# A change to a kernel

A Trainium2 kernel in raw Bass. Each change is traced through the code before it is run; then its result is given, and at the end why.

## The inputs

From the reference program:

~~~python
kernel_name = 'mk_flamingo_gated_d1_seqx_r4_f23f47'
~~~

The reference program's inputs, by name, type and shape:

~~~text
x: float32 [32, 112, 256]
ctx_1024: float32 [32, 375, 256]
g_xattn: float32 [1]
g_ffn: float32 [1]
L0_xattn_Wq: float32 [256, 256]
L0_xattn_bq: float32 [256]
L0_xattn_Wk: float32 [256, 256]
L0_xattn_bk: float32 [256]
L0_xattn_Wv: float32 [256, 256]
L0_xattn_bv: float32 [256]
L0_xattn_Wo: float32 [256, 256]
L0_xattn_bo: float32 [256]
L0_ffn_r1_w: float32 [128, 262]
L0_ffn_r1_b: float32 [128]
L0_ffn_r2_w: float32 [32, 128]
L0_ffn_w_up: float32 [32, 1024, 256]
L0_ffn_w_down: float32 [32, 256, 512]
L0_ffn_a_up: float32 [16, 256, 256]
L0_ffn_a_down: float32 [16, 256, 128]
~~~

## The kernel

This version passes the check below. Parts that the changes do not touch are left out, as marked.

~~~python
from contextlib import ExitStack
import numpy as np
import concourse.bass as bass
from concourse import mybir
F32 = mybir.dt.float32
BF16 = mybir.dt.bfloat16
I32 = mybir.dt.int32
ALU = mybir.AluOpType
ACT = mybir.ActivationFunctionType
X = mybir.AxisListType.X
NB, T, C = 32, 112, 256
NH, DH = 16, 16
WINDOW = 128
assert T <= WINDOW
GB = 4
NG = NB // GB
NT = GB * T
HU = 4
NU = NH // HU
GU = GB * NU
# ... lines 21 to 26 stand in the diff
ROW = C + NE
FIND = 8
FINDS = -(-CAP // FIND)
PAD = FIND * FINDS
HALF = PAD // 2
WAKE = 8
assert HALF % FIND == 0 and HC <= HALF
NCH, CHB = 4, NB // 4
GROUP_OF = (4, 4, 8, 16)
LISTS = len(GROUP_OF)
FIRST_OF = [sum(GROUP_OF[:g]) for g in range(LISTS + 1)]
assert FIRST_OF[LISTS] == NE
LCH = [128 // n for n in GROUP_OF]
LT = [NB // n * T for n in LCH]
LIST_BANKS = (3, 6, 7, 2)
LAST_ROUNDS = {11: (0,), 12: (1,), 13: (2, 3)}
RANKS, FOUND_AHEAD = 4, 5
LIST_PARTS = RANKS + FINDS + 1
LIST_STEPS = {
    1: [(e, k) for e in (0, 1) for k in (2, 2, 3, 3, 4, 4, 4)],
    2: [(1, 4), (2, 4), (2, 4), (3, 2), (3, 3)] + [(3, 4)] * 4 + [(e, k) for e in (4, 5) for k in (2, 3, 3, 4, 4, 4, 4)],
    3: [(6, 4), (7, 4), (8, 4), (8, 4)] + [(e, k) for e in range(9, 13) for k in (2, 3, 4, 4, 4)]}
BASES_IN, PLACED_IN = {2: 2, 7: 3}, {2: 1, 6: 2, 14: 3}
LISTED = 16
STARTED = {1: RANKS + FOUND_AHEAD, 2: 0, 3: 0}
LIST_AT = [(at, g, STARTED[g] + n) for g, steps in LIST_STEPS.items() for n, at in enumerate(steps)]
assert all(STARTED[g] + len(steps) >= LIST_PARTS for g, steps in LIST_STEPS.items())
# ... lines 54 to 59 left out
ABOVE, NOWHERE = float(2 << DBITS), float(3 << DBITS - 1)
KE = INTER // 128
KD = KE + 1
WE_COLS = 2 * 2 * INTER + KE * C
WA_COLS = 2 * 2 * AINTER + C
SCALE = 0.05
TAB = {}
_at = 0
for _name, _n in (("ident", 128), ("cos", T), ("sin", T), ("causal", T), ("parity", 2),
                  ("rev", NE), ("chunk", 128), ("seek", PAD), ("spare", 2), ("share", 1)):
    TAB[_name] = slice(_at, _at + _n)
    _at += _n
TAB_COLS = _at
TAB_FIRST = TAB["parity"].stop
def table():
    t = np.zeros((128, TAB_COLS), np.float32)
    t[:, TAB["ident"]] = np.eye(128)
    half = DH // 2
    freq = (1.0 / 10000.0 ** (np.arange(half, dtype=np.float32) / half)).astype(np.float32)
    ang = np.arange(T, dtype=np.float32)[None, :] * freq[:, None]
    row = np.arange(128)
    t[:, TAB["cos"]] = np.cos(ang)[row % half]
    t[:, TAB["sin"]] = np.sin(ang)[row % half] * np.where(row % DH < half, -1.0, 1.0)[:, None]
    q = np.arange(T)
    t[:T, TAB["causal"]] = np.where(q[None, :] > q[:, None], -1e30, 0.0)
    t[:, TAB["rev"]] = 1 - np.arange(NE) / NE
# ... lines 86 to 92 stand in the diff
BOUND_COLS = (CANDS + 1) * ROUNDS + CANDS + 1
SRT_COLS = BOUND_COLS + 4 * ROUNDS
def search_table():
    t = np.zeros((128, SRT_COLS), np.float32)
    for r, step in enumerate(STEPS_OF):
        t[:, r * (CANDS + 1):r * (CANDS + 1) + CANDS] = -step
        t[:, BOUND_COLS + 4 * r:BOUND_COLS + 4 * r + 4] = [0.5 - 3 * step, 0.5 - 2 * step, step - 0.5, 2 * step - 0.5]
    return t
LAYOUTS = sorted(set(GROUP_OF))
LAY, LAY_COLS = {}, 0
for _n in LAYOUTS:
    LAY[_n] = (slice(LAY_COLS, LAY_COLS + _n), slice(LAY_COLS + _n, LAY_COLS + _n + 1))
    LAY_COLS += _n + 1
PARTS_OF = [n // NCH for n in LCH]
REGROUP = sum(PARTS_OF)
WAY = {"regroup": [sum(PARTS_OF[:g]) for g in range(LISTS)], "spread": REGROUP,
       "chunk": {n: REGROUP + LISTS + 2 * i for i, n in enumerate(LAYOUTS)},
       "before": {n: REGROUP + LISTS + 2 * i + 1 for i, n in enumerate(LAYOUTS)}}
WAYS = REGROUP + LISTS + 2 * len(LAYOUTS)
def lists_table():
    t = np.zeros((128, LAY_COLS), np.float32)
    row = np.arange(128)
    for n in LAYOUTS:
        t[:, LAY[n][0]] = (row[:, None] % n) == np.arange(n)[None, :]
        t[:, LAY[n][1]] = (row // n * (NB // (128 // n) * T) - TOKENS)[:, None]
    return t
def ways_table():
    t = np.zeros((128, WAYS, 128), np.float16)
    row = np.arange(128)
    for g, n in enumerate(GROUP_OF):
        chunk, expert = row // n, FIRST_OF[g] + row % n
        for h in range(PARTS_OF[g]):
            t[:, WAY["regroup"][g] + h] = (row[:, None] == chunk // PARTS_OF[g] * NE + expert) & (chunk % PARTS_OF[g] == h)
        t[:, WAY["spread"] + g] = row[:, None] == expert
    for n in LAYOUTS:
        t[:, WAY["chunk"][n]] = row[:, None] % n == row[None, :] % n
        t[:, WAY["before"][n]] = t[:, WAY["chunk"][n]] * (row[:, None] // n < row[None, :] // n)
# ... lines 130 to 135 left out
        self.sem = sem
    def __call__(self, eng):
        eng.sem_inc(self.sem, 1)
class Chain:
    def __init__(self, eng, sem):
        self.eng, self.sem, self.base, self.n = eng, sem, 0, 0
# ... lines 142 to 150 left out
    def leave(self, trips):
        assert self.n == self.per_trip, (self.sem, self.n, self.per_trip)
# ... lines 153 to 173 left out
EARLY_ROWS = (slice(0, 16), slice(16, 24), slice(24, 28))
# ... lines 175 to 179 left out
HIDDEN_ROWS, HIDDEN_BANK = 11, 1
TABLES = 13
SETUP = 2
def at_step(s, lag, front, own, prev):
    found = []
    for kind, items in enumerate(KINDS):
        items = FRONT_FIRST if kind == 0 and not own else items
        for n, (when, what, j) in enumerate(items):
            when += lag
            if kind == 0:
                assert when < STEPS
# ... lines 191 to 199 left out
BS, BO, BM = (0, 1, 2, 3), 4, (5, 6, 7)
BANKS_FIRST = {("K", 0): BM[0], ("K", 1): BM[1], ("V", 0): BM[2], ("X", 0): BS[2], ("X", 1): BS[3],
# ... lines 202 to 212 left out
def program(nc, d, ctx):
    def sb(name, shape, dt=F32):
        return ctx.enter_context(nc.sbuf_tensor(name, shape, dt))
    def sem(name):
        return ctx.enter_context(nc.semaphore(name))
    tab = sb("tab", [128, TAB_COLS])
    ident = tab[:, TAB["ident"]]
    wts = sb("wts", [T, NB, NE])
    hpre = sb("hpre", [HID, TOKENS])
    we = [[sb(f"we{s}{j}", [128, WE_COLS]) for j in range(2)] for s in range(2)]
# ... lines 223 to 225 left out
    r2t = sb("r2t", [HID, NE])
# ... lines 227 to 229 left out
    needed, same, half = sb("needed", [128, CANDS + 1], F16)[:], sb("same", [128, 128], F16)[:], sb("half", [128, 128], F16)[:]
# ... lines 231 to 235 left out
    banks += [ctx.enter_context(nc.psum_tensor(f"bank{i}", [128, 512], F32)) for i in range(4, 8)]
    ARENA = 25440
    arena = sb("arena", [128, ARENA])
    used = [0]
    def take(parts, shape, dt=F32):
        n = int(np.prod(shape))
        words = n if dt in (F32, I32) else (n + 1) // 2
        a = arena[:, used[0]:used[0] + words]
        used[0] += words
        assert used[0] <= ARENA, used[0]
        a = a if dt == F32 else a.bitcast(dt)
        names = "abcd"[:len(shape)]
        if len(shape) > 1:
            a = a.rearrange(f"p ({' '.join(names)}) -> p {' '.join(names)}", **dict(zip(names, shape)))
        return a[0:parts]
    wq, wk, wv = (take(128, [2, C]) for _ in range(3))
    ctxt = [take(128, [2, NT]) for _ in range(2)]
    xin = take(T, [GB, C])
    xn = take(T, [GB, C])
    xnt = take(128, [2, NT])
    proj = [take(128, [NT]) for _ in range(2)]
    prot = [take(128, [NT]) for _ in range(2)]
    assert NG % 2 == 0
    qt = [take(128, [2, NT])]
    kt = [take(128, [2, NT])]
    free_early = used[0]
    qt.append(take(128, [2, NT]))
    kt.append(take(128, [2, NT]))
# ... lines 264 to 270 stand in the diff
    mv1, mv2, mv3 = (take(T, [GB, 2]) for _ in range(3))
    rs1, rs2, tmp4 = (take(T, [GB]) for _ in range(3))
    bns = take(T, [GB, 6])
    kz = [take(128, [2, 2, T]) for _ in range(2)]
    vx = [take(T, [GB * NH // 2, 4, DH]) for _ in range(2)]
    nmx = [take(T, [2, HU]) for _ in range(2)]
    pr = [take(T, [HU, T]) for _ in range(2)]
    prt = [take(T, [HU, T]) for _ in range(4)]
    den = [take(T, [NH]) for _ in range(2)]
    rden, rdenx = take(T, [NH]), take(T, [C])
# ... lines 281 to 289 stand in the diff
    used[0] = 0
    prb, w0, w1 = (take(T, [NB, NE]) for _ in range(3))
    top8, key8 = (take(T, [NB, 8]) for _ in range(2))
    sc = take(T, [CHB, NCH, NE])
    sc_flat = sc.rearrange("p j c e -> p (j c e)")
    col = [take(T, [NB]) for _ in range(4)]
    assert used[0] <= free_early
    se = take(128, [CHB * T])
    digit_bits = [take(128, [CHB * T], I32) for _ in range(DIGITS)]
    digit = [take(128, [CHB * T], F16) for _ in range(DIGITS)]
    live = [digit[0]] + [take(128, [CHB * T], F16) for _ in range(DIGITS - 1)]
    over = take(128, [CHB * T], F16)
    junk = [take(128, [CHB * T], F16) for _ in range(CANDS)]
    reached, scalar_cand = take(128, [CANDS + 1]), take(128, [2])
    cnt = take(128, [4], F16)
    found = take(128, [DIGITS])
    lay = take(128, [LAY_COLS])
    ways = take(128, [WAYS, 128], F16)
    bound, low = take(128, [2], F16), [take(128, [1]) for _ in range(2)]
    bound_of = take(128, [LISTS, 2])
    kept = [None] + [take(128, [LT[g]], F16) for g in range(1, LISTS)]
    ranks = [take(128, [max(LT)], BF16) for _ in range(4)]
    bases = take(128, [LISTS, 2])
    at = [take(128, [PAD], I32).bitcast(mybir.dt.uint32) for _ in range(LISTS)]
    row_id = [take(128, [PAD]) for _ in range(LISTS)]
    ones = take(128, [T])
    used[0] = 0
    xr = [take(HC, [2, ROW]) for _ in range(4)]
    xet = [take(128, [2, CAP]) for _ in range(2)]
    th = [take(128, [CAP]) for _ in range(2)]
    gs = [take(128, [CAP]) for _ in range(2)]
    hh = [take(128, [KD, CAP]) for _ in range(2)]
    yt = [take(128, [2, CAP]) for _ in range(2)]
    yr = [take(HC, [2, C]) for _ in range(2)]
    fill = hpre[0:HC, 0:2 * ROW].rearrange("p (s c) -> p s c", s=2)
    zero = hpre[0:HC, 0:2 * C].rearrange("p (s c) -> p s c", s=2)
# ... lines 326 to 331 stand in the diff
    s_xin = sem("x_in")
    s_ctx = [sem("ctx_in0"), sem("ctx_in1")]
    s_mv1, s_rs1, s_xn, s_xnt = sem("mean1"), sem("rstd1"), sem("xn_ready"), sem("xnt_ready")
    s_xb = sem("bias_added")
    s_m = [sem("front_written"), sem("out_written"), sem("route_written")]
    s_mf = [sem("front_read"), sem("out_read"), sem("route_read")]
    s_proj, s_rot, s_rope, s_kz, s_v = (sem(n) for n in ("proj_ready", "rotated", "roped", "kz_ready", "v_ready"))
    s_s, s_mx, s_exp, s_ptr = sem("scores_ready"), sem("max_ready"), sem("exp_ready"), sem("probs_turned")
    s_pte = [sem("prt_even"), sem("prt_odd")]
    s_pv, s_rden, s_rdx, s_rt, s_rdent, s_att, s_x1 = (sem(n) for n in (
        "pv_done", "rden_ready", "rden_spread", "rden_turned", "rden_kept", "att_ready", "x1_ready"))
    s_ln2, s_rs2, s_mv3, s_st, s_xout, s_xfc = (sem(n) for n in (
        "ln2_stats", "rstd2", "xf_stats", "stats_ready", "x1_stored", "xf_kept"))
    s_mean, s_size, s_zc = sem("xf_mean"), sem("xf_sizes"), sem("zeros_counted")
    s_xft, s_ln2a = sem("xft_ready"), sem("xf_ready")
    s_dve, s_pool = sem("vector_chain"), sem("pool_chain")
    x_rows = d["x"].rearrange("(n p) c -> p n c", p=T)
    o_rows = d["out"][0:TOKENS, :].rearrange("(n p) c -> p n c", p=T)
    t_rows = d["rows"][0:TOKENS, :].rearrange("(n p) c -> p n c", p=T)
    block = ctx.enter_context(nc.Block())
    plain = Plain(sem("waits_carried"))
    GV = {}
    for s, per in ((s_mv1, 1), (s_rs1, 1), (s_xn, 1), (s_xb, 1), (s_xnt, 2), (s_proj, 4), (s_rot, 4),
                   (s_rope, 4), (s_kz, GB), (s_v, 2), (s_s, GU), (s_mx, GU // 2), (s_exp, GU), (s_ptr, GU),
                   (s_pte[0], GU // 2), (s_pte[1], GU // 2), (s_pv, GU // 2), (s_att, GB),
                   (s_rden, GB), (s_rdx, GB), (s_rt, GB), (s_rdent, GB), (s_x1, GB), (s_ln2, 1), (s_ln2a, 1), (s_mean, 1), (s_size, 1), (s_zc, 1), (s_rs2, 1), (s_mv3, 1), (s_st, 1),
                   (s_xft, 3), (s_xout, 16), (s_xfc, 16)):
# ... lines 359 to 381 left out
    def keep_warm(times, weights, data, bank=BS[0]):
        for _ in range(times):
            nc.tensor.matmul(banks[bank][0:T, 0:NT], weights, data, start=True, stop=True)
# ... lines 385 to 390 left out
    def load_expert(e, j):
        for i in range(PIECES):
            cols = slice(i * PIECE, (i + 1) * PIECE)
            nc.sync.dma_start(we[j // 2][j % 2][:, cols], d["w_experts"][e][:, cols]).then_inc(w_sem[j], 16)
# ... lines 395 to 412 left out
    assert EARLY_ROWS[-1].stop == EARLY
    LATE = slice(EARLY, NB)
    def bound_at(r):
        at = r * (CANDS + 1) + CANDS
        return srt[:, at:at + 1]
    def ahead(r, first, n):
        at = BOUND_COLS + 4 * r + first
        return srt[:, at:at + n]
    def routing_scalar(act):
        def shifted_exp(rows, count):
            act.wait_ge(s_sub, count)
            nc.scalar.activation(w0[:, rows, :], w0[:, rows, :], ACT.Exp).then_inc(s_e, 1)
# ... lines 425 to 441 left out
    def logits(pe, rows, bank, start=0):
        for b in range(rows.start, rows.stop):
            pe.wait_ge(s_mf[2], FIRST[2] + len(ROUTE) * (b // GB + 1))
            at = start + (b - rows.start) * NE
# ... lines 446 to 448 left out
    def routing_tensor(pe):
        logits(pe, LATE, BS[0])
        for j in range(CHB):
            if j % GB == 0:
                pe.wait_ge(s_scr, j // GB + 1)
            last = nc.tensor.transpose(banks[2 + j // GB][:, (j % GB) * T:(j % GB + 1) * T],
                                       sc_flat[:, j * 128:(j + 1) * 128], ident[0:T, 0:T])
# ... lines 456 to 481 left out
        for h in range(2):
            if h == 1:
                pe.wait_ge(s_wake, 1)
                keep_warm(3, ident[0:T, 0:T], tab[0:T, 0:NT])
# ... lines 486 to 495 left out
        nc.tensor.matmul(out, ways[:, WAY["before"][n], :], counts[:, g, 1:3], start=True, stop=False)
# ... lines 497 to 499 left out
    def shift_logits(dve, link, rows, bank, count, start=0):
        n = rows.stop - rows.start
        dve.wait_ge(s_lg, count)
        lg = banks[bank][0:T, start:start + n * NE].rearrange("p (b e) -> p b e", e=NE)
        link(nc.vector.tensor_reduce(col[0][:, rows], lg, X, ALU.max))
        link(nc.vector.tensor_tensor(w0[:, rows, :], lg, over_e(col[0][:, rows]), ALU.subtract))
        dve.sem_inc(s_sub, 1)
    def choose(dve, link, rows, part, count):
        n = rows.stop - rows.start
        c = [a[:, rows] for a in col]
        p, u, v = (a[:, rows, :] for a in (prb, w0, w1))
        second = lambda a: over_e(a[:, rows, 1])
# ... lines 512 to 517 left out
        elif part in (2, 6):
            values, out = (prb, top8) if part == 2 else (w0, key8)
            for b in range(rows.start, rows.stop):
# ... lines 521 to 524 left out
        elif part == 4:
            link(nc.vector.scalar_tensor_tensor(u, v, 0.0, over_b(tab[0:T, TAB["rev"]], n), ALU.is_ge, ALU.mult))
# ... lines 527 to 530 left out
        elif part == 8:
            for b in range(rows.start, rows.stop, min(n, CHB)):
                at = slice(b, b + min(n, CHB))
# ... lines 534 to 537 left out
    def token_weights(link, part):
# ... lines 539 to 544 left out
        else:
            chunk = part - 3
            at = slice(chunk * CHB, (chunk + 1) * CHB)
            nc.vector.tensor_tensor(wts[:, at, :], sc[:, :, chunk, :], over_e(col[3][:, at]), ALU.mult).then_inc(s_wts, 1)
    def search_setup(link):
# ... lines 550 to 552 left out
        nc.vector.tensor_copy(same, tab[:, TAB["chunk"]])
        nc.vector.tensor_scalar(half, tab[:, TAB["chunk"]], 0.5, None, ALU.mult)
        for g in range(LISTS):
            nc.vector.tensor_copy(place[g][:, LT[g]:], tab[:, TAB["seek"]])
        link(nc.vector.tensor_scalar(shift, tab[:, TAB["seek"]], -1.0, None, ALU.add))
    def routing_vector(dve, link):
# ... lines 559 to 563 left out
        def take_digit(k, h):
            half_of = slice(h * GB * T, (h + 1) * GB * T)
# ... lines 566 to 568 left out
        def to_float(k, h):
            half_of = slice(h * GB * T, (h + 1) * GB * T)
# ... lines 571 to 626 left out
        for i in range(FINDS):
            last = find(0, i)
            if (i + 1) * FIND == HALF:
                link(last)
                list_rows(dve, link, 0, slice(0, HALF))
# ... lines 632 to 637 left out
        list_rows(dve, link, 0, slice(HALF, PAD))
# ... lines 639 to 642 left out
    def list_part(dve, link, g, part, digits=None, sums=None):
# ... lines 644 to 666 left out
        elif part == RANKS + FINDS:
            list_rows(dve, link, g, slice(0, PAD))
# ... lines 669 to 671 left out
    def list_rows(dve, link, g, some):
        row = row_id[g][:, some]
        link(nc.vector.scalar_tensor_tensor(row, at[g][:, some], lay[:, LAY[GROUP_OF[g]][1]], shift[:, some], ALU.add, ALU.subtract))
        link(nc.vector.scalar_tensor_tensor(row, at[g][:, some], float(LT[g]), row, ALU.is_lt, ALU.mult))
        dve.sem_inc(s_found, 1)
    def list_slots(dve, g, h, rows):
        dve.wait_ge(s_placed, h + 1 if g == 0 else 2 * g + 2)
        return nc.vector.tensor_scalar(slot_row[:, h, FIRST_OF[g]:FIRST_OF[g + 1]], rows, tab[0:HC, TAB["spare"]][:, h:h + 1], None,
# ... lines 680 to 692 left out
    def experts_pool(pool):
# ... lines 694 to 696 left out
        def fetch(e, h):
            nc.gpsimd.indirect_dma_start(xr[e % 4][:, h, :], None, d["rows"], bass.IndirectOffsetOnAxis(
                ap=slot_row[:, h, e:e + 1], axis=0)).then_inc(s_xr[e % 4], 16)
        def add(e):
# ... lines 701 to 704 left out
            for h in range(2):
                if e == NE - 1 and h == 1:
                    pool.wait_ge(s_yr, NE + 1)
                nc.gpsimd.indirect_dma_start(d["out"], bass.IndirectOffsetOnAxis(
                    ap=slot_row[:, h, e:e + 1], axis=0), yr[e % 2][:, h, :], None,
# ... lines 710 to 724 left out
    def experts_scalar(act):
# ... lines 726 to 728 left out
        def expert(e, j, last):
            for k in range(KD):
# ... lines 731 to 733 left out
                nc.scalar.activation(th[m % 2], banks[m % 4][:, 0:CAP], ACT.Tanh, scale=0.5).then_inc(s_th, 1)
# ... lines 735 to 747 left out
    def experts_vector(dve, link):
        def turned(e, j, halves=False):
            dve.wait_ge(s_yw, e + 1)
            wait(dve, s_added, 32 * (e - 1))
            for h in range(2):
                last = nc.vector.tensor_scalar(yr[j % 2][:, h, :], banks[7][0:HC, h * C:(h + 1) * C],
                                               xr[j][:, h, bass.ds(C + e, 1)], None, ALU.mult)
                if halves or h == 1:
# ... lines 756 to 787 left out
    def experts_tensor(pe):
        def turn_rows(e, j, loads):
            pe.wait_ge(s_xr[j], 32 * loads)
            wait(pe, s_xet, e)
            for c in range(2):
                for h in range(2):
                    last = nc.tensor.transpose(banks[4][:, c * CAP + h * HC:c * CAP + (h + 1) * HC],
                                               xr[j][:, h, c * 128:(c + 1) * 128], ident[0:HC, 0:HC])
            last.then_inc(s_xrt, 1)
        def up(e, j, k):
            n, m = KD * e + k, KD * j + k
            wait(pe, s_hh, n - 3)
            w, width, at = (we[j // 2][j % 2], INTER, k * 128) if k < KE else (wa[j // 2], AINTER, 0)
# ... lines 801 to 806 left out
        def down(e, j, k):
# ... lines 808 to 810 left out
            w, col0 = (we[j // 2][j % 2], 4 * INTER + k * C) if k < KE else (wa[j // 2], 4 * AINTER)
# ... lines 812 to 816 left out
        def turn_back(e, j):
# ... lines 818 to 821 left out
            for h in range(2):
                for o in range(2):
                    last = nc.tensor.transpose(banks[7][0:HC, h * C + o * 128:h * C + (o + 1) * 128],
                                               yt[j % 2][:, o, h * HC:(h + 1) * HC], ident)
# ... lines 826 to 857 left out
        keep_warm(1, ident[0:T, 0:T], tab[0:T, 0:NT])
        list_bases(pe, 1, banks[7][:, 0:2])
        keep_warm(3, ident[0:T, 0:T], tab[0:T, 0:NT])
# ... lines 861 to 868 left out
    def _(sp):
# ... lines 870 to 873 left out
        for dst, name in ((wo, "wo"), (r1t, "r1t"), (r1s, "r1s"), (r1b, "r1b"), (r2t[:], "r2t")):
            nc.sync.dma_start(dst, d[name]).then_inc(s_const, 16)
        def fill_slots():
            sp.wait_ge(s_filled, 1)
            nc.sync.dma_start(d["rows"][TOKENS:TOKENS + CAP, :].rearrange("(s p) c -> p s c", p=HC),
# ... lines 879 to 881 left out
        def group(g, par, front, own, prev, _=1):
# ... lines 883 to 889 left out
                plain(sp)
                wait(sp, s_xb, g + 1)
                plain(sp)
                nc.sync.dma_start(xin, x_rows[:, bass.ds(GB * (g + 1), GB), :]).then_inc(s_xin, 16)
                if not prev:
                    fill_slots()
                    load_pair(0, 0)
                    nc.sync.dma_start(srt, d["search"]).then_inc(s_dig, 16)
            if prev:
                wait(sp, s_x1, GB * g)
                plain(sp)
                nc.sync.dma_start(o_rows[:, bass.ds(GB * (g - 1), GB), :], x1[1 - par]).then_inc(s_xout, 16)
            if prev:
                wait(sp, s_ln2a, g)
                plain(sp)
                nc.sync.dma_start(t_rows[:, bass.ds(GB * (g - 1), GB), 0:C], xf).then_inc(s_xfc, 16)
        sp.sem_inc(s_xfc, 1)
        groups(nc.sync.Fori, group)
        attention_done(sp)
        nc.sync.dma_start(lay, d["lists"]).then_inc(s_lay, 16)
        nc.sync.dma_start(ways, d["ways"]).then_inc(s_lay, 16)
        load_pair(1, 1)
        sp.wait_ge(s_wts, NCH)
        nc.sync.dma_start(t_rows[:, :, C:C + NE], wts[:]).then_inc(s_wout, 16)
        experts_sync(sp)
    @block.gpsimd
# ... lines 916 to 921 stand in the diff
            wait(pool, s_mv1, n + 1)
            plain(pool)
            link(nc.gpsimd.tensor_scalar(tmp4, mv1[:, :, 1], 1e-5, None, ALU.add))
            signal(pool, nc.gpsimd.tensor_tensor(rs1, tmp4, half_pow[:, 0:4], ALU.pow), s_rs1, n + 1)
        def add_bias(n, par):
            wait(pool, s_xin, 16 * (n + 1))
            pool.wait_ge(s_gate, 3)
            wait(pool, s_ln2a, n - 1)
            wait(pool, s_xout, 16 * (n - 1))
            for b in range(GB):
                last = nc.gpsimd.tensor_tensor(x1[par][:, b, :], xin[:, b, :], gbo, ALU.add)
            signal(pool, last, s_xb, n + 1)
        def rope(n, par, z):
            wait(pool, s_rot, 4 * n + z + 1)
            link(nc.gpsimd.tensor_tensor(prot[z % 2].rearrange("p (b t) -> p b t", b=GB),
                                         prot[z % 2].rearrange("p (b t) -> p b t", b=GB),
                                         tab[:, TAB["sin"]].unsqueeze(1).to_broadcast([128, GB, T]), ALU.mult))
            if z < 2:
                wait(pool, s_kz, GB * (n - 1))
                dst = kt[par][:, z, :]
            else:
                wait(pool, s_s, GU * (n - 1))
                dst = qt[par][:, z - 2, :]
            signal(pool, nc.gpsimd.tensor_tensor(dst, pcos[z % 2], prot[z % 2], ALU.add), s_rope, 4 * n + z + 1)
        def spread(n, par, b):
            if b == 0:
                wait(pool, s_rope, 4 * n + 2)
            wait(pool, s_s, GU * n + NU * (b - 1))
            signal(pool, nc.gpsimd.tensor_tensor(
                kz[b % 2], kt[par][:, :, b * T:(b + 1) * T].unsqueeze(2).to_broadcast([128, 2, 2, T]),
                tab[:, TAB["parity"]].unsqueeze(1).unsqueeze(3).to_broadcast([128, 2, 2, T]),
                ALU.mult), s_kz, GB * n + b + 1)
        def ln2_rstd(r):
            wait(pool, s_ln2, r + 1)
            plain(pool)
            link(nc.gpsimd.tensor_scalar(tmp4, mv2[:, :, 1], 1e-5, None, ALU.add))
            signal(pool, nc.gpsimd.tensor_tensor(rs2, tmp4, half_pow[:, 0:4], ALU.pow), s_rs2, r + 1)
        def router_stats(r):
# ... lines 960 to 965 stand in the diff
            link(nc.gpsimd.tensor_scalar(tmp4, tmp4, float(C), None, ALU.mult))
            signal(pool, nc.gpsimd.tensor_tensor(st[:, :, 4], tmp4, half_pow[:, 4:8], ALU.pow), s_st, r + 1)
        def group(g, par, front, own, prev, _=1):
            if own:
                spread(g, par, 1)
            if front:
                ln1_rstd(g + 1)
                rope(g + 1, 1 - par, 0)
            if own:
                spread(g, par, 2)
            if front:
                rope(g + 1, 1 - par, 1)
                if not own:
                    spread(g + 1, 1 - par, 0)
            if prev:
                ln2_rstd(g - 1)
            if front and own:
                rope(g + 1, 1 - par, 2)
            if own:
                spread(g, par, 3)
            if front and own:
                rope(g + 1, 1 - par, 3)
            if prev:
                router_stats(g - 1)
            if front:
                add_bias(g + 1, 1 - par)
# ... lines 992 to 997 left out
    def _(act):
# ... lines 999 to 1001 left out
        nc.scalar.dma_start(tab[:, 0:TAB_FIRST], d["table"][:, 0:TAB_FIRST]).then_inc(s_tab, 16)
        nc.scalar.dma_start(gbo, d["bo"].partition_broadcast(T)).then_inc(s_bo, 16)
        nc.scalar.dma_start(bvb, d["bv"].partition_broadcast(T)).then_inc(s_const, 16)
        nc.scalar.dma_start(tab[:, TAB_FIRST:], d["table"][:, TAB_FIRST:]).then_inc(s_const, 16)
        act.wait_ge(s_gl, 16)
        nc.scalar.activation(gates[:, 0:2], gates[:, 0:2], ACT.Tanh).then_inc(s_gate, 1)
        act.wait_ge(s_gate, 2)
        def item(q, par, kind, what, j, n, first, tail):
            src = banks[BANKS_FIRST[what, j] if first else BM[kind]]
            if what == "H" and tail:
                src = banks[BS[HIDDEN_BANK]]
            wait(act, s_m[kind], len(KINDS[kind]) * q + n + 1)
            if what == "X":
                if j == 0:
                    wait(act, s_proj, 4 * q)
                nc.scalar.copy(xnt[:, :, 2 * j * T:2 * (j + 1) * T],
                               src[:, 0:4 * T].rearrange("p (c t) -> p c t", c=2)).then_inc(s_xnt, 1)
                act.wait_ge(s_xnt, 2 * q + j + 1)
                act.sem_inc(s_mf[kind], 1)
            elif what in "KQ":
                z = j + (2 if what == "Q" else 0)
                wait(act, s_rot, 4 * q + z - 1)
                nc.scalar.activation(proj[z % 2], src[:, 0:NT], ACT.Identity, bias=bqk[:, z:z + 1],
                                     scale=1.0 if z < 2 else DH ** -0.5).then_inc(s_proj, 1)
                act.wait_ge(s_proj, 4 * q + z + 1)
                act.sem_inc(s_mf[kind], 1)
            elif what == "T":
                nc.scalar.copy(xft[:, :, 2 * j * T:2 * (j + 1) * T],
                               src[:, 0:4 * T].rearrange("p (c t) -> p c t", c=2)).then_inc(s_xft, 1)
# ... lines 1031 to 1038 stand in the diff
                act.wait_ge(s_fo, 16 * 2)
                nc.scalar.activation(hpre[:, bass.ds(q * NT, NT)], src[:, 0:NT], ACT.Gelu,
                                     bias=r1b[:, 0:1]).then_inc(s_mf[kind], 1)
                if tail:
                    nc.scalar.activation(spare[:, 1:2], gates[:, 2:3], ACT.Exp)
        def items(g, par, s, front, own, prev, early):
            for kind, back, what, j, n in at_step(s, 0, front, own, prev):
                if what not in "VO" and (what in "XTS" and s % 2 == 0) == early and not (own and (what, j) == ("K", 0)):
                    item(g - back, (par + back) % 2, kind, what, j, n, front and not own, not front and not own)
            for kind, back, what, j, n in at_step(s, 1, front, own, prev) if own and early else ():
                if (what, j) == ("K", 0):
                    item(g - back, (par + back) % 2, kind, what, j, n, False, False)
        def group(g, par, front, own, prev, _=1):
            for s in range(STEPS):
                for back, u in unit_at(s, TURN, own, prev):
                    if u % 2 == 1:
                        wait(act, s_ptr, GU * (g - back) + u + 1)
                        wait(act, s_pv, GU // 2 * (g - back) + u // 2 - 1)
                        nc.scalar.copy(prt[u % 4].rearrange("p a b -> p (a b)"),
                                       banks[BS[u % 4]][0:T, 0:HU * T]).then_inc(s_pte[1], 1)
                items(g, par, s, front, own, prev, True)
                if own:
                    wait(act, s_mx, GU // 2 * g + s // 2 + 1)
                    wait(act, s_ptr, GU * g + s - 1)
                    b, k = s // NU, s % NU
                    if k == 0:
# ... lines 1065 to 1088 left out
                if not front and step in RAISED:
                    h = RAISED.index(step)
                    act.wait_ge(s_sub, h + 1)
                    rows = EARLY_ROWS[h]
                    nc.scalar.activation(w0[:, rows, :], w0[:, rows, :], ACT.Exp).then_inc(s_e, 1)
# ... lines 1094 to 1099 left out
    def _(dve):
# ... lines 1101 to 1121 left out
        def rotate(n, z):
# ... lines 1123 to 1127 left out
            nc.vector.tensor_tensor(pcos[z % 2].rearrange("p (b t) -> p b t", b=GB),
                                    proj[z % 2].rearrange("p (b t) -> p b t", b=GB),
                                    tab[:, TAB["cos"]].unsqueeze(1).to_broadcast([128, GB, T]),
                                    ALU.mult).then_inc(s_rot, 1)
        def rotate_first(z, some):
            n = some.stop - some.start
            cols = slice(some.start * T, some.stop * T)
# ... lines 1135 to 1139 left out
            each = lambda name: tab[:, TAB[name]].unsqueeze(1).to_broadcast([128, n, T])
# ... lines 1141 to 1146 left out
        def values(q, par, j, kind, n, bank):
            wait(dve, s_m[kind], len(KINDS[kind]) * q + n + 1)
            wait(dve, s_pv, GU // 2 * (q - 1))
            for b in range(2):
                last = nc.vector.tensor_tensor(
                    vx[par][:, (2 * j + b) * (NH // 2):(2 * j + b + 1) * (NH // 2), 0:4:3, :],
                    bank[0:T, b * C:(b + 1) * C].rearrange("p (h two d) -> p h two d", two=2, d=DH),
# ... lines 1154 to 1157 left out
        def residual(q, par, b, kind, n):
            wait(dve, s_m[kind], len(KINDS[kind]) * q + n + 1)
            wait(dve, s_xb, q + 1)
            signal(dve, nc.vector.scalar_tensor_tensor(x1[par][:, b, :], banks[BM[kind]][0:T, 0:C], gates[0:T, 0:1],
                                                       x1[par][:, b, :], ALU.mult, ALU.add),
                   s_x1, GB * q + b + 1)
            dve.sem_inc(s_mf[kind], 1)
        def residual_stats(q, par, b):
            if b == GB - 2:
                for i in range(GB - 1):
                    last = nc.vector.bn_stats(bns[:, i, :], x1[par][:, i, :])
                link(last, plain)
                for i in range(GB - 1):
                    last = nc.vector.bn_aggr(mv2[:, i, :], bns[:, i, :])
                link(last)
            if b == GB - 1:
                link(nc.vector.bn_stats(bns[:, b, :], x1[par][:, b, :]), plain)
                link(nc.vector.bn_aggr(mv2[:, b, :], bns[:, b, :]))
                dve.sem_inc(s_ln2, 1)
        def ln2_apply(r, par):
            wait(dve, s_rs2, r + 1)
            wait(dve, s_xfc, 1 + 16 * r)
            for b in range(GB):
                last = nc.vector.tensor_scalar(xf[:, b, :], x1[par][:, b, :], mv2[:, b, 0:1], rs2[:, b:b + 1],
                                               ALU.subtract, ALU.mult)
            signal(dve, last, s_ln2a, r + 1)
        def xf_stats(r, part):
            if part == "mean":
                for b in range(GB):
                    last = nc.vector.bn_stats(bns[:, b, :], xf[:, b, :])
                link(last, plain)
                for b in range(GB):
# ... lines 1190 to 1195 stand in the diff
            elif part == "max":
                link(nc.vector.tensor_reduce(st[:, :, 3], xf, X, ALU.max))
                dve.sem_inc(s_mv3, 1)
            else:
                wait(dve, s_size, r + 1)
                for b in range(GB):
                    last = nc.vector.tensor_scalar(size[:, b, :], size[:, b, :], 1e-6, None, ALU.is_lt, ALU.add,
                                                   accum_out=st[:, b, 5:6])
                last.then_inc(s_zc, 1)
        def group(g, par, front, own, prev, _=1):
            for s in range(STEPS):
                for back, u in unit_at(s, DENOM, own, prev):
                    if u % NU == 0:
                        wait(dve, s_exp, GU * (g - back) + u + NU)
                        nc.vector.reciprocal(rden, den[u // NU % 2]).then_inc(s_rden, 1)
                for back, u in unit_at(s, ATT, own, prev):
                    if u % NU == 0:
                        wait(dve, s_rdent, GB * (g - back) + u // NU + 1)
                        wait(dve, s_pv, GU // 2 * (g - back) + (u + NU) // 2)
                        nc.vector.tensor_tensor(attt.rearrange("p c t -> p (c t)"), banks[BO][:, 0:2 * T],
                                                rdent.rearrange("p c t -> p (c t)"), ALU.mult).then_inc(s_att, 1)
                if own and s % 2 == 0:
                    wait(dve, s_s, GU * g + s + 2)
                    nc.vector.tensor_reduce(nmx[s // 2 % 2], pairs[s // 2 % 2][0:T, :, 0:HU * T].rearrange(
                        "p u (h k) -> p u h k", h=HU), X, ALU.max, negate=True).then_inc(s_mx, 1)
                for back, u in unit_at(s, TURN, own, prev):
# ... lines 1222 to 1250 left out
                if front and s in rotates:
# ... lines 1252 to 1254 left out
                    else:
                        rotate_first(z, slice(0, 1))
# ... lines 1257 to 1259 left out
                if own and not prev and s < 2:
                    rotate_first(2 + s, slice(1, GB))
# ... lines 1262 to 1267 left out
                if not front and step in SHIFTED:
                    h = SHIFTED.index(step)
                    rows = EARLY_ROWS[h]
                    shift_logits(dve, link, rows, BM[0], rows.stop // GB, rows.start // GB % GB * GB * NE)
# ... lines 1272 to 1282 left out
        nc.vector.tensor_copy(identb, tab[0:T, TAB["ident"]][:, 0:T]).then_inc(s_setup, 1)
        nc.vector.tensor_copy(causalb, tab[0:T, TAB["causal"]]).then_inc(s_setup, 1)
# ... lines 1285 to 1288 left out
    def _(pe):
        def hidden_rows(out):
            for c in range(2):
                nc.tensor.matmul(out[:, 0:NT], r1t[:, c, :], xft[:, c, :], start=(c == 0), stop=False)
        def item(q, par, loads, kind, what, j, n, first, tail, between):
# ... lines 1294 to 1298 left out
            if what in "XT":
                rows = xn if what == "X" else xf
# ... lines 1301 to 1304 left out
                for c in range(2):
                    for h in range(2):
                        last = nc.tensor.transpose(out[:, (2 * c + h) * T:(2 * c + h + 1) * T],
                                                   rows[:, 2 * j + h, c * 128:(c + 1) * 128], ident[0:T, 0:T])
            elif what in "KQ":
                if what == "K":
                    pe.wait_ge(s_ctx[par], 16 * loads)
                else:
                    wait(pe, s_xnt, 2 * (q + 1))
                w, src = (wk, ctxt[par]) if what == "K" else (wq, xnt)
                for c in range(2):
                    last = nc.tensor.matmul(out[:, 0:NT], w[:, c, j * 128:(j + 1) * 128], src[:, c, :],
                                            start=(c == 0), stop=(c == 1))
            elif what == "O":
                wait(pe, s_att, GB * q + j + 1)
                for c in range(2):
                    last = nc.tensor.matmul(out[0:T, 0:C], attt[:, c, :], wo[:, c, :],
                                            start=(c == 0), stop=(c == 1))
            elif what == "V":
                pe.wait_ge(s_ctx[par], 16 * loads)
                for h in range(2):
                    for c in range(2):
                        last = nc.tensor.matmul(out[0:T, h * C:(h + 1) * C],
                                                ctxt[par][:, c, (2 * j + h) * T:(2 * j + h + 1) * T], wv[:, c, :],
                                                start=(c == 0), stop=(c == 1))
            elif what == "S":
# ... lines 1331 to 1338 stand in the diff
                    out = banks[BS[HIDDEN_BANK]]
# ... lines 1340 to 1346 stand in the diff
            if s == 0 and not prev:
                pe.wait_ge(s_q0, 2)
            elif s == (0 if prev else NU):
                wait(pe, s_rope, 4 * (g + 1))
            if k == 0:
                wait(pe, s_kz, GB * g + b + 1)
            for i in range(2):
                wait(pe, s_pte[i], GU // 2 * g + s // 2 - 1)
                nc.tensor.matmul(banks[BS[(s + i) % 4]][0:T, 0:HU * T], identb,
                                 causalb.unsqueeze(1).to_broadcast([T, HU, T]), start=True, stop=False)
            for t in range(2):
                for i in range(2):
                    rows = slice(32 * (k + i), 32 * (k + i) + 32)
                    last = nc.tensor.matmul(banks[BS[(s + i) % 4]][0:T, 2 * t * T:2 * (t + 1) * T],
                                            qt[par][rows, t, b * T:(b + 1) * T], kz[b % 2][rows, t, :, :],
                                            start=False, stop=(t == 1))
                    if t == 1:
                        last.then_inc(s_s, 1)
        def turn(q, u):
            wait(pe, s_exp, GU * q + u + 1)
            for j in range(HU):
                last = nc.tensor.transpose(banks[BS[u % 4]][0:T, j * T:(j + 1) * T], pr[u % 2][:, j, :],
                                           ident[0:T, 0:T])
            last.then_inc(s_ptr, 1)
        def weigh(q, par, u):
            b, k = u // NU, u % NU
# ... lines 1373 to 1378 left out
            for j in range(HU):
                for i in range(2):
                    h = head_of(k + i, j)
                    rows = slice(32 * (k + i), 32 * (k + i) + 32)
                    last = nc.tensor.matmul(
                        banks[BO][rows, j // 2 * T:(j // 2 + 1) * T],
# ... lines 1385 to 1387 left out
        def turn_sums(q, b):
            wait(pe, s_rdx, GB * q + b + 1)
            for c in range(2):
                last = nc.tensor.transpose(banks[BO][:, (2 + c) * T:(3 + c) * T], rdenx[:, c * 128:(c + 1) * 128],
                                           ident[0:T, 0:T])
# ... lines 1393 to 1397 left out
        def early_logits(early):
# ... lines 1399 to 1404 left out
            logits(pe, slice(early * GB, (early + 1) * GB), BM[0], early % GB * GB * NE)
        def group(g, par, front, own, prev, loads=1):
            for s in range(STEPS):
# ... lines 1408 to 1434 left out
                if not front and not own:
                    for early in LOGITS.get(s + STEPS, ()):
                        early_logits(early)
                    if s == HIDDEN_ROWS:
                        pe.wait_ge(s_xft, 3 * (NG - 1) + 2)
# ... lines 1440 to 1443 left out
        pe.wait_ge(s_setup, 1)
        ones_like = warm.bitcast(BF16)
        keep_warm(WARM, ones_like[:, 0:T], ones_like)
        pe.wait_ge(s_wk, 16)
        pe.sem_inc(s_mf[2], FIRST[2])
        groups(nc.tensor.Fori, group)
        routing_tensor(pe)
        experts_tensor(pe)
def kernel(**inputs):
    import concourse.bacc as bacc
    from concourse.bass_utils import run_bass_kernel_spmd
    a = {n: np.asarray(v) for n, v in inputs.items()}
    halves = lambda w: np.ascontiguousarray(w.T.reshape(2, 128, -1).transpose(1, 0, 2))
    up = a["L0_ffn_w_up"].transpose(0, 2, 1).reshape(NE, 2, 128, 2 * INTER).transpose(0, 2, 1, 3).reshape(NE, 128, -1)
    down = a["L0_ffn_w_down"].transpose(0, 2, 1).reshape(NE, KE, 128, C).transpose(0, 2, 1, 3).reshape(NE, 128, -1)
    aup = a["L0_ffn_a_up"].transpose(0, 2, 1).reshape(NGRP, 2, 128, 2 * AINTER).transpose(0, 2, 1, 3)
    adown = a["L0_ffn_a_down"].transpose(0, 2, 1)
    r1 = a["L0_ffn_r1_w"]
    ctx_t = a["ctx_1024"][:, :T].transpose(2, 0, 1).reshape(2, 128, NG, NT).transpose(2, 1, 0, 3)
    arrays = {
        "x": a["x"].reshape(TOKENS, C),
        "ctx": ctx_t,
        "table": table(),
        "search": search_table(), "lists": lists_table(), "ways": ways_table(),
        "wq": halves(a["L0_xattn_Wq"]), "wk": halves(a["L0_xattn_Wk"]),
        "wv": halves(a["L0_xattn_Wv"]), "wo": halves(a["L0_xattn_Wo"]),
# ... lines 1470 to 1476 stand in the diff
    }
    arrays = {f"{n}_in": np.ascontiguousarray(v) for n, v in arrays.items()}
    nc = bacc.Bacc("TRN2", target_bir_lowering=False, num_devices=1)
    d = {n[:-3]: nc.dram_tensor(n, v.shape, mybir.dt.from_np(v.dtype), kind="ExternalInput").ap()
         for n, v in arrays.items()}
    d["out"] = nc.dram_tensor("rows_out", (TOKENS + CAP, C), F32, kind="ExternalOutput").ap()
    d["rows"] = nc.dram_tensor("rows", (TOKENS + CAP, ROW), F32).ap()
    build(nc, d)
    r = run_bass_kernel_spmd(nc, [arrays], core_ids=[0])
    return r.results[0]["rows_out"][:TOKENS].reshape(NB, T, C)
~~~

## The check

Each version is built for the chip and then run in the instruction-level simulator with its race detector on. The run must end, and the outputs must be finite and agree with the reference within bounds. A version can fail by a data race, a semaphore race, a deadlock, NaN or inf, wrong values, a read of memory that it has not written, or a refusal by the build. The simulator fills memory that was never written with NaN and refuses most reads of bytes that still belong to an earlier tile.

## Change 1, to the kernel above

~~~diff
--- before.py
+++ after.py
@@ -21,6 +21,8 @@
 NE, NGRP, INTER, AINTER = 32, 16, 512, 128
 HID = 128
 NST = 6
+QR = 32
+assert GB * QR == 128
 TOKENS = NB * T
 CAP = int(1.25 * TOKENS / NE)
 HC = CAP // 2
@@ -86,7 +88,7 @@
     t[:, TAB["parity"]] = (row[:, None] // DH) % 2 == np.arange(2)[None, :]
     t[:, TAB["chunk"]] = (row[:, None] % NE) == (row[None, :] % NE)
     t[:, TAB["seek"]] = 1 + np.arange(PAD)
-    t[:, TAB["share"]] = np.where(row == NST - 1, 1.0 / C, 1.0)[:, None]
+    t[:, TAB["share"]] = np.where(row % QR == NST - 1, 1.0 / C, 1.0)[:, None]
     t[:, TAB["spare"]] = TOKENS + row[:, None] + HC * np.arange(2)[None, :]
     return t
 STEPS_OF = [4 ** (ROUNDS - 1 - r) for r in range(ROUNDS)]
@@ -264,7 +266,7 @@
     wo = take(128, [2, C])
     bqk = take(128, [4])
     bvb, gbo = take(T, [C]), take(T, [C])
-    r1t, r1s = take(128, [2, HID]), take(NST, [HID])
+    r1t, r1s = take(128, [2, HID]), take(128, [GB, HID])
     r1b = take(128, [1])
     identb, causalb = take(T, [T], BF16), take(T, [T], BF16)
     half_pow = take(T, [8])
@@ -281,9 +283,9 @@
     rdent, attt = take(128, [2, T]), take(128, [2, T])
     x1 = [take(T, [GB, C]) for _ in range(2)]
     xf = take(T, [GB, C])
-    st = take(T, [GB, NST])
+    st = take(T, [GB, QR])
     xft = we[1][0][:, 0:2 * NT].rearrange("p (c t) -> p c t", c=2)
-    stt = we[1][0][0:NST, 2 * NT:3 * NT]
+    stt = we[1][0][:, 2 * NT:2 * NT + T]
     pcos = [we[1][1][:, i * NT:(i + 1) * NT] for i in range(2)]
     warm = we[1][0][0:T, 0:NT // 2]
     size = we[1][0][0:T, 3 * NT:3 * NT + GB * C].rearrange("p (b c) -> p b c", b=GB)
@@ -326,6 +328,7 @@
     s_tab, s_const, s_wv = sem("tables_in"), sem("weights_in"), sem("value_weights_in")
     s_q0 = sem("first_queries_roped")
     s_wk, s_wq, s_bqk, s_bo = sem("key_weights_in"), sem("query_weights_in"), sem("qk_bias_in"), sem("out_bias_in")
+    s_stz = sem("statistics_cleared")
     s_filled, s_gl = sem("filling_made"), sem("gates_in")
     s_fo = sem("filling_out")
     s_setup, s_gate = sem("vector_setup"), sem("gates_ready")
@@ -916,6 +919,7 @@
     def _(pool):
         link = Chain(pool, s_pool)
         nc.gpsimd.memset(hpre[0:HC, 0:2 * ROW], 0.0).then_inc(s_filled, 1)
+        nc.gpsimd.memset(st, 0.0).then_inc(s_stz, 1)
         nc.gpsimd.memset(half_pow[:, 0:4], -0.5)
         link(nc.gpsimd.memset(half_pow[:, 4:8], 0.5))
         def ln1_rstd(n):
@@ -960,6 +964,7 @@
             wait(pool, s_mean, r + 1)
             plain(pool)
             link(nc.gpsimd.tensor_scalar(tmp4, mv3[:, :, 1], float(C) / (C - 1), None, ALU.mult))
+            pool.wait_ge(s_stz, 1)
             link(nc.gpsimd.tensor_tensor(st[:, :, 1], tmp4, half_pow[:, 4:8], ALU.pow))
             link(nc.gpsimd.tensor_tensor(tmp4, mv3[:, :, 0], mv3[:, :, 0], ALU.mult))
             link(nc.gpsimd.tensor_tensor(tmp4, tmp4, mv3[:, :, 1], ALU.add), plain)
@@ -1031,8 +1036,7 @@
                 act.wait_ge(s_xft, 3 * q + j + 1)
                 act.sem_inc(s_mf[kind], 1)
             elif what == "S":
-                nc.scalar.activation(stt, src[0:NST, 0:NT], ACT.Copy,
-                                     scale=tab[0:NST, TAB["share"]]).then_inc(s_xft, 1)
+                nc.scalar.activation(stt, src[:, 0:T], ACT.Copy, scale=tab[:, TAB["share"]]).then_inc(s_xft, 1)
                 act.wait_ge(s_xft, 3 * q + 3)
                 act.sem_inc(s_mf[kind], 1)
             elif what == "H":
@@ -1190,6 +1194,7 @@
                     last = nc.vector.bn_aggr(mv3[:, b, :], bns[:, b, :])
                 link(last)
                 dve.sem_inc(s_mean, 1)
+                dve.wait_ge(s_stz, 1)
                 nc.vector.tensor_copy(st[:, :, 0], mv3[:, :, 0])
             elif part == "min":
                 link(nc.vector.tensor_reduce(st[:, :, 2], xf, X, ALU.min))
@@ -1331,8 +1336,7 @@
                 wait(pe, s_st, q + 1)
                 wait(pe, s_mv3, q + 1)
                 wait(pe, s_zc, q + 1)
-                for b in range(GB):
-                    last = nc.tensor.transpose(out[0:NST, b * T:(b + 1) * T], st[:, b, :], ident[0:T, 0:T])
+                last = nc.tensor.transpose(out[:, 0:T], st.rearrange("p b n -> p (b n)"), ident[0:T, 0:T])
             elif what == "H":
                 wait(pe, s_xft, 3 * (q + 1))
                 if tail:
@@ -1340,7 +1344,8 @@
                 else:
                     hidden_rows(out)
                 between()
-                last = nc.tensor.matmul(out[:, 0:NT], r1s, stt, start=False, stop=True)
+                for b in range(GB):
+                    last = nc.tensor.matmul(out[:, b * T:(b + 1) * T], r1s[:, b, :], stt, start=False, stop=(b == GB - 1))
             last.then_inc(s_m[kind], 1)
         def scores(g, par, s, prev):
             b, k = s // NU, s % NU
@@ -1470,7 +1475,7 @@
         "bqk": np.concatenate([a["L0_xattn_bk"].reshape(2, 128), a["L0_xattn_bq"].reshape(2, 128)]).T,
         "bv": a["L0_xattn_bv"], "bo": a["L0_xattn_bo"],
         "gates": np.concatenate([a["g_xattn"], a["g_ffn"]]),
-        "r1t": halves(r1[:, :C]), "r1s": r1[:, C:].T, "r1b": a["L0_ffn_r1_b"].reshape(HID, 1),
+        "r1t": halves(r1[:, :C]), "r1s": np.stack([np.pad(r1[:, C:].T, ((QR * b, 128 - NST - QR * b), (0, 0))) for b in range(GB)], axis=1), "r1b": a["L0_ffn_r1_b"].reshape(HID, 1),
         "r2t": a["L0_ffn_r2_w"].T,
         "w_experts": np.concatenate([up, down], axis=2),
         "w_adapters": np.concatenate([aup.reshape(NGRP, 128, -1), adown], axis=2),
~~~

### Trace

1. Hunks in order.
- Constants: `QR = 32`, `GB * QR == 128` (4 × 32 holds).
- Table: `share` is 1/C on rows 5, 37, 69, 101.
- `r1s` grows from [6, 128] to [128, 4, 128].
- `st` grows from [T, 4, 6] to [T, 4, 32]; `stt` becomes [128, T] in `we[1][0]`.
- New semaphore `s_stz`.
- Pool: `memset(st, 0.0).then_inc(s_stz, 1)`.
- Pool `router_stats`: `pool.wait_ge(s_stz, 1)` before `st[:, :, 1]`.
- ScalarE item "S": copies `src[:, 0:T]` on 128 partitions, with the scale on 128 partitions.
- VectorE `xf_stats`: `dve.wait_ge(s_stz, 1)` before `st[:, :, 0]`.
- TensorE item "S": one transpose of [112, 128] into `out[:, 0:T]` in place of four.
- TensorE item "H": four matmuls into `out[:, b*T:(b+1)*T]`.
- Host: `r1s` is padded to [128, 4, 128].

2. Does the first phase still fit `ARENA = 25440` words, given `assert used[0] <= ARENA`? `take` counts words per partition, with T = 112, NT = 448, C = 256.
- `wq, wk, wv`: 1536. `ctxt`: 1792, giving 3328. `xin`, `xn`: 2048, giving 5376. `xnt`: 896, giving 6272.
- `proj`, `prot`: 1792, giving 8064. `qt[0]`, `kt[0]`: 1792, so `free_early` = 9856. `qt[1]`, `kt[1]`: 11648.
- `wo` 512, `bqk` 4, `bvb`, `gbo` 512: 12676. `r1t` 256: 12932.
- `r1s` old 128: 13060. `r1b` 1, `identb`, `causalb` 56 each, `half_pow` 8: 13181.
- `mv1..3` 24, `rs1, rs2, tmp4` 12, `bns` 24: 13241.
- `kz` 2 × 448: 14137. `vx` 2 × (32 × 4 × 16) = 4096: 18233. `nmx` 16: 18249.
- `pr` 896: 19145. `prt` 1792: 20937. `den` 32, `rden` 16, `rdenx` 256: 21241.
- `rdent`, `attt` 448: 21689. `x1` 2048: 23737. `xf` 1024: 24761. `st` old 24: 24785.
- The change adds 512 − 128 = 384 and 128 − 24 = 104, for a total of 25273 words, or 101092 bytes against 101760.
The first phase fits with 167 words to spare. The print leaves out no line between 235 and 359, so no `take` is missing. The old total of 24785 lies below ARENA; the constant also bounds the later phases, whose `take` lines are unchanged. `arena` itself does not grow.

3. Does the shift in the arena move a first-phase buffer under a second-phase one? Second-phase buffers past `free_early` start at whatever `used[0]` is after `col`, which is unchanged. First-phase buffers after `r1s` move up by 384 words.
- The second-phase buffers used early are held below `free_early` by `assert used[0] <= free_early`.
- `lay` and `ways` are loaded after `attention_done(sp)`.
- `search_setup` writes `same`, `half`, `place`, `shift`. `same` and `half` are separate `sb` tensors. `place` and `shift` are defined in lines left out.
- `st` now ends at word 25273, previously 24785. The other search buffers past `col` are written after logits that depend on the last "H" item.
No printed line shows an early writer in that range.

4. Is every byte of `st` written before the transpose reads it? Columns 0–5 are written each group, and columns 6–31 only by the memset. TensorE waits `s_st`, `s_mv3` and `s_zc` ≥ q + 1. `s_st` is signalled at the end of `router_stats`, after `pool.wait_ge(s_stz, 1)`. `s_stz` is attached to the memset itself, so the memset is complete before the first read. It is 1 from then on, so the wait passes on every later trip. The memset depends on no wait, so no cycle forms.

5. Is each writer of `st` ordered after the memset?
- Pool columns 1 and 4 come behind `pool.wait_ge(s_stz, 1)`.
- VectorE column 0 comes behind `dve.wait_ge(s_stz, 1)`.
- Column 2 ("min"), column 3 ("max") and column 5 (`accum_out=st[:, b, 5:6]`) have no wait of their own. They are covered if "mean" comes first in VectorE's stream. The dispatch lines (1222–1250) are left out.
- A second chain exists. `ln2_apply` waits `s_rs2`, which Pool signals after `link(nc.gpsimd.memset(half_pow[:, 4:8], 0.5))`. All these writers read `xf` or its derivative, so they follow `ln2_apply`.
The explicit wait in "mean", the first listed part, is the edge that does not rest on Pool's program order.

6. `s_stz` has one increment and waits for 1, so only one increment can meet them. The printed lines contain no clear of it. The neighbouring memsets on Pool write `hpre` and `half_pow`, which are disjoint from `st`. GpSimd touches only SBUF here, which is legal.

7. Transpose. The input is [112, 128] contiguous, since `st` is a full [4, 32] block, with `ident[0:112, 0:112]`. The output is `out[:, 0:112]` fp32, 448 bytes inside one bank. Partition 32b + n holds statistic n of batch b, and partitions 32b + 6 to 32b + 31 hold zeros. The bank now has all four quadrants written, where before it was only quadrant 0. Items "T" and "H" already write 128 partitions of this bank under the `s_m`/`s_mf` handshake per kind, whose TensorE wait sits in lines 1294–1298, left out. The three removed transposes carried no waits, and `last.then_inc(s_m[kind], 1)` still fires once.

8. ScalarE copy. `src[:, 0:T]` is fully written by step 7. The scale is a [128, 1] pointer with 1/256 at `row % 32 == 5`, matching column 5 of each batch. `stt` covers columns 896–1008 of `we[1][0]`. `xft` ends at 896 and `size` starts at 1344, so nothing overlaps. `we[1][0]` is reloaded by `load_pair(1, 1)` after `attention_done(sp)`. The next write of `stt` in group q + 1 follows "H" of group q on TensorE, through `s_m`.

9. Values. `r1s[:, b, :]` has the six weight rows at 32b to 32b + 5, with pads (0, 122), (32, 90), (64, 58), (96, 26), each summing to 128. The contraction over 128 partitions of `stt` picks batch b's statistics, and the other batches' finite statistics are multiplied by 0. For b = 0 the output columns are 0–112 and for b = 3 they are 336–448, matching token order in `xft`. The DMA shape [128, 4, 128] matches the SBUF shape. The dtype comes from `r1`, and `np.pad` keeps it.

10. Accumulation. `hidden_rows` starts with `start=(c == 0)` over columns 0–448 and sets the bits there. The Trainium skill, "PSUM — Partial Sum Buffer", states that a matmul without `first_mm` adds where the bit is set, so all four slices accumulate. It also states that `last_mm` has no observable effect, so `stop` on b = 3 alone does not change the sums. A `first_mm` into that bank from `between()` would have broken the old single matmul equally. `s_m` is incremented on the last matmul, and that page states matmuls complete in program order.

11. Weighing. Space fits by 167 words, the padding is initialised, the values agree, and the semaphore counts are unchanged. The riskiest new access is the Pool memset of `st` against VectorE's writes to columns 2, 3 and 5. It is closed by `dve.wait_ge(s_stz, 1)` in "mean", provided that part runs first. A smaller risk lies in the shifted arena overlap of step 3. The version is expected to pass.

Verdict before the run: it passes the check (chance of passing: 82 in 100).

### Result

The version passed the check. It also gave the right result on a Trainium2 chip.

## Why change 1 passed

A near version failed with a data race:

~~~text
PsumBankConflict: PSUM bank conflict (core 0): PE WRITE(bank7) and the earlier PE WRITE(bank7) both use PSUM bank 7, partitions 0-31, and nothing orders them: the earlier instruction is PE instruction #467 and engine PE is only synchronized with PE instructions through #450. PSUM collision: two Tensor Engine matmuls from different row tiles (stationary operands at SBUF partitions 0 and 32, tiling mode 32x128) write the same PSUM bank quadrant (partitions 0-127 and 0-127) without ordering. The PE array runs different row tiles of one tiling mode concurrently; on trn2 this is NRT error 1004 (PSUM_COLLISION) at 4 or more fp32 columns per matmul and silently wrong sums at 1-2 columns.
[cut]
~~~

From that version to this one:

~~~diff
--- before.py
+++ after.py
@@ -267,5 +267,5 @@
     bqk = take(128, [4])
     bvb, gbo = take(T, [C]), take(T, [C])
-    r1t, r1s = take(128, [2, HID]), take(128, [HID])
+    r1t, r1s = take(128, [2, HID]), take(128, [GB, HID])
     r1b = take(128, [1])
     identb, causalb = take(T, [T], BF16), take(T, [T], BF16)
@@ -1346,7 +1346,5 @@
                 between()
                 for b in range(GB):
-                    rows = slice(QR * b, QR * (b + 1))
-                    last = nc.tensor.matmul(out[:, b * T:(b + 1) * T], r1s[rows, :], stt[rows, :],
-                                            start=False, stop=(b == GB - 1))
+                    last = nc.tensor.matmul(out[:, b * T:(b + 1) * T], r1s[:, b, :], stt, start=False, stop=(b == GB - 1))
             last.then_inc(s_m[kind], 1)
         def scores(g, par, s, prev):
@@ -1478,5 +1476,5 @@
         "bv": a["L0_xattn_bv"], "bo": a["L0_xattn_bo"],
         "gates": np.concatenate([a["g_xattn"], a["g_ffn"]]),
-        "r1t": halves(r1[:, :C]), "r1s": np.tile(np.pad(r1[:, C:].T, ((0, QR - NST), (0, 0))), (GB, 1)), "r1b": a["L0_ffn_r1_b"].reshape(HID, 1),
+        "r1t": halves(r1[:, :C]), "r1s": np.stack([np.pad(r1[:, C:].T, ((QR * b, 128 - NST - QR * b), (0, 0))) for b in range(GB)], axis=1), "r1b": a["L0_ffn_r1_b"].reshape(HID, 1),
         "r2t": a["L0_ffn_r2_w"].T,
         "w_experts": np.concatenate([up, down], axis=2),
~~~

The statistics of batch b now sit on partitions 32b to 32b + 5 of `stt`, and four matmuls add them into one bank. The near version sliced `r1s[rows, :]` and `stt[rows, :]` with `rows = slice(QR * b, QR * (b + 1))`, so each matmul became a 32-row tile starting at partition 0, 32, 64 or 96. All four write 128 partitions of `out`, at different columns of the same bank. The message names the pair by stationary operands at SBUF partitions 0 and 32, mode 32x128, bank 7, which fits b = 0 and b = 1; `BM = (5, 6, 7)` ends in that bank.

The rule comes from the message and from the Trainium skill, "PSUM — Partial Sum Buffer", which agree: different row tiles of one tiling mode may not write one bank × quadrant at once, and software must order them.

This version keeps it right with `matmul(out[:, b * T:(b + 1) * T], r1s[:, b, :], stt, ...)`. Both operands start at partition 0 and span 128 rows, so no second row tile exists. The batch is selected by `np.pad(..., (QR * b, 128 - NST - QR * b))`, whose zeros cancel the other batches; `memset(st, 0.0)` keeps the 26 unused columns per batch finite. The passing `scores` uses row slices too, but sends tile `i` to its own bank, `BS[(s + i) % 4]`.

The trace in hindsight. One phrase is wrong as written: the pads of step 9 each sum to 122, and only with the six weight rows do they make 128. Step 9 quoted the deciding operands, `r1s[:, b, :]` contracted over 128 partitions, but checked only values, shapes and dtype; steps 9 and 10 never asked whether the four matmuls are different row tiles sharing a bank, the risk the near version shows. Step 11 ranked the memset of `st` highest. Step 2's sum recounts to 25273 words, 167 spare. Steps 3, 5 and 7 rested on left-out lines: `place` and `shift`, the order of the `xf_stats` parts, and TensorE's bank wait. Step 10 dismissed `between()` by comparison with the old code, its body unseen. The run reported no race, so the doubts of steps 3 and 5 are settled for the checker; the values were also right on the chip.

To carry over. When one matmul is split into several that write column slices of one PSUM bank, check the start partition and row count of each one's operands: 32-row slices at different partitions are separate row tiles and need separate banks, a wait or an explicit drain, while zero-padded 128-row operands avoid the tiling.
